# A change to a kernel

A Trainium2 kernel in Tile for eight cores. Each change is traced through the code before it is run; then its result is given, and at the end why.

## The reference

~~~python
import numpy as np
import jax
import jax.numpy as jnp
def _softmax(x, axis=-1):
    return jax.nn.softmax(x, axis=axis)
def _gelu(x):
    return jax.nn.gelu(x, approximate=True)
def _silu(x):
    return jax.nn.silu(x)
def _sigmoid(x):
    return jax.nn.sigmoid(x)
def _layernorm(x, axis=-1, eps=1e-5):
    m = jnp.mean(x, axis=axis, keepdims=True)
    v = jnp.var(x, axis=axis, keepdims=True)
    return (x - m) / jnp.sqrt(v + eps)
def _scatter_add(tgt, idx, src, axis=0):
    return tgt.at[idx].add(src)
def _segment_sum(src, seg, n):
    return jax.ops.segment_sum(src, seg, n)
kernel_name = 'mk_rec_standalone_d1_rec_724ae1'
def setup_float32(seed: int = 0):
    np.random.seed(seed)
    _w = jnp.asarray
    def _rec_inputs():
        import jax
        import jax.numpy as jnp
        _rk = jax.random.key(0)
        r_feature_emb = 7.22013e-05 + 1.00017 * jax.random.normal(jax.random.fold_in(_rk, 1), (4096, 32, 64), jnp.float32)
        return r_feature_emb
    r_feature_emb = _rec_inputs()
    def _L0_rec_setup():
        import jax, jax.numpy as jnp
        import numpy as np
        from itertools import combinations
        NUM_FIELDS = 32
        EMBED = 64
        PAIRS = np.array(list(combinations(range(NUM_FIELDS), 2)), dtype=np.int32)
        key = jax.random.key(0)
        k1, k2 = jax.random.split(key)
        feature_emb = jax.random.normal(k1, (4096, NUM_FIELDS, EMBED), dtype=jnp.float32)
        W = jax.random.normal(k2, (PAIRS.shape[0], EMBED, EMBED), dtype=jnp.float32) * (1.0 / np.sqrt(EMBED))
        return {'feature_emb': feature_emb, 'W': W}
    _L0_rec_all = _L0_rec_setup()
    _L0_rec_in = {k: v for k, v in _L0_rec_all.items() if k in ('W', )}
    del _L0_rec_all
    return {
        "r_feature_emb": r_feature_emb,
        "L0_rec_W": _L0_rec_in["W"],
    }
def reference_float32(r_feature_emb, L0_rec_W):
    import jax
    import jax.numpy as jnp
    def _L0_rec_ref(feature_emb, W):
        import jax, jax.numpy as jnp
        import numpy as np
        from itertools import combinations
        NUM_FIELDS = 32
        EMBED = 64
        PAIRS = np.array(list(combinations(range(NUM_FIELDS), 2)), dtype=np.int32)
        idx_i = jnp.asarray(PAIRS[:, 0])
        idx_j = jnp.asarray(PAIRS[:, 1])
        v_i = feature_emb[:, idx_i, :]
        v_j = feature_emb[:, idx_j, :]
        proj = jnp.einsum('bpe,pfe->bpf', v_i, W)
        return proj * v_j
    y = _L0_rec_ref(r_feature_emb, L0_rec_W)
    return y
_drawn_inputs = setup_float32
def setup_float32(seed=0):
    import zlib
    import numpy as np
    out = dict(_drawn_inputs(seed))
    spreads = {}
    factors = {}
    for name, (base, spread) in spreads.items():
        noise = np.random.default_rng([zlib.crc32(name.encode()), seed]).standard_normal(out[name].shape)
        drawn = base * np.exp(spread * noise) if base else spread * noise
        out[name] = jnp.asarray(drawn.astype(out[name].dtype))
    for name, factor in factors.items():
        out[name] = (out[name] * factor).astype(out[name].dtype)
    return out
def setup_inputs():
    return {k: jnp.asarray(v).astype(jnp.bfloat16) for k, v in setup_float32(0).items()}
def reference(**inputs):
    out = reference_float32(**{k: v.astype(jnp.float32) for k, v in inputs.items()})
    return jax.tree.map(lambda v: v.astype(jnp.bfloat16), out)
~~~

## The kernel

This version passes the check below.

~~~python
from contextlib import ExitStack
from concourse import bass, mybir
from concourse.libnrt import PhysicalAddress, get_dma_mask_from_physical, logical_to_physical_core_id
from concourse.masks import make_identity
NF = 32
E = 64
NP = 496
CP = 32
SUB = 8
HEAD = 2 * SUB
NEAR = HEAD + 1
NT = 4
NB = 3
LAG = 2
GROUPS = [list(range(8))]
OPENING = [(1, 2), (4, 5, 6), (3, 7)]
STEADY = [(1, 2, 5, 6), (3, 7, 4)]
LENDER = 4
FAR_LENDERS = (4, 5)
BORROWERS = (0, 1)
SIBLING = 1
FAR_ROUND = 2
BF = mybir.dt.bfloat16
F32 = mybir.dt.float32
ENG = mybir.EngineType
OFF = [i * (NF - 1) - i * (i - 1) // 2 for i in range(NF)]
def input_shard_spec():
    return {}
def segments(p0, p1):
    out = []
    for i in range(NF - 1):
        lo, hi = max(p0, OFF[i]), min(p1, OFF[i] + NF - 1 - i)
        if lo < hi:
            out.append((i, lo, hi, i + 1 + lo - OFF[i]))
    return out
def chip_cores(arm):
    me = arm.logical % 8
    return me, [logical_to_physical_core_id(arm.logical - me + r, arm.node_id_4) for r in range(8)]
def kernel(tc, ins, outs):
    nc = tc.nc
    x = ins["r_feature_emb"].rearrange("(h t b) f e -> h t b (f e)", t=NT, b=128)
    w = ins["L0_rec_W"].rearrange("p f e -> (p f) e")
    out = outs[0].rearrange("(k t b) p f -> k t b (p f)", b=128, t=NT)
    chunks = [(0, HEAD)] + [(p, p + CP) for p in range(HEAD, NP, CP)]
    rounds = [(c, t) for c in range(len(chunks)) for t in range(NT)]
    with (
        tc.sbuf_pool(name="const", bufs=1) as const,
        tc.sbuf_pool(name="wt", bufs=2) as wt_pool,
        tc.sbuf_pool(name="xt", bufs=4) as xt_pool,
        tc.sbuf_pool(name="stage", bufs=6) as st_pool,
        tc.sbuf_pool(name="slots", bufs=1) as sl_pool,
        tc.psum_pool(name="pt", bufs=2) as pt_pool,
        tc.psum_pool(name="pm", bufs=3) as pm_pool,
        tc.manual_schedule(engines={ENG.SP, ENG.PE, ENG.Activation, ENG.DVE, ENG.Pool}),
        ExitStack() as stack,
    ):
        slots = [[None] + [sl_pool.tile([128, CP * E], BF, name=f"slot{b}_{p}") for p in range(1, 8)] for b in range(NB)]
        wns = [const.tile([128, (b - a) // SUB, 4, E], BF, name=f"wn{a}") for a, b in chunks]
        far = const.tile([128, NT, (NF - NEAR) * E], BF, name="far")
        cc = stack.enter_context(
            tc.collective(
                replica_groups=GROUPS,
                shared_outs=[s[:] for sl in slots for s in sl[1:]] + [wn[:] for wn in wns[1:]] + [far[:]],
                sems=3 + NB + len(OPENING) + (NB - 1) * len(STEADY),
                alternate_barrier_sems=True,
            )
        )
        books, done, credit, pool = cc.sems[0], cc.sems[1:3], cc.sems[3 : 3 + NB], cc.sems[3 + NB :]
        landed = [[pool.pop() for _ in (STEADY if b else OPENING)] for b in range(NB)]
        def arrivals(rnd):
            return STEADY if rnd else OPENING
        warm = const.tile([128, 1], BF, name="warm")
        nc.vector.memset(warm[:], 0.0)
        nc.scalar.copy(warm[:], warm[:])
        ident = const.tile([128, 128], BF, name="ident")
        make_identity(nc, ident[:])
        xs = [const.tile([128, NEAR * E], BF, name=f"x{t}") for t in range(NT)]
        near = NEAR * E
        first = (SUB + 1) * E
        share = NT // len(FAR_LENDERS)
        loan_x = const.tile([128, share, (NF - NEAR) * E], BF, name="loan_x")
        def load_w(c, **kw):
            p0, p1 = chunks[c]
            src = w[p0 * E : p1 * E, :].rearrange("(u q s) e -> q u (s e)", q=128, s=4)
            nc.sync.dma_start(out=wns[c][:].rearrange("q u s e -> q u (s e)"), in_=src, **kw)
        def load_far(h):
            nc.sync.dma_start(out=far[:], in_=x[h][:, :, near:].rearrange("t b c -> b t c"))
        def load_x(h, t, a, b):
            nc.sync.dma_start(out=xs[t][:, a:b], in_=x[h, t][:, a:b])
        def field(t, i, n=1):
            src, lo = (xs[t][:], i) if i < NEAR else (far[:, t, :], i - NEAR)
            return src[:, lo * E : (lo + n) * E]
        load_w(0)
        for arm in tc.SwitchCoreId([ENG.SP], n=128):
            h = arm.logical % 8
            load_x(h, 0, 0, first)
            load_x(h, 0, first, near)
            for t in range(1, NT):
                load_x(h, t, 0, near)
            if h in FAR_LENDERS:
                u = share * FAR_LENDERS.index(h)
                nc.sync.dma_start(
                    out=loan_x[:], in_=x[SIBLING, u : u + share, :, near:].rearrange("t b c -> b t c")
                )
            elif h == 0:
                load_far(h)
        pid = nc.sync.partition_id()
        root = pid == 0
        reader = pid > BORROWERS[-1]
        load_w(1, cond=reader)
        def flip_w(c, wt, u, m, copies):
            ps = pt_pool.tile([E, 8, 128], BF, name="ps")
            for k in range(m):
                for s in range(4):
                    nc.tensor.transpose(ps[:, 4 * k + s, :], wns[c][:, u + k, s, :], ident[:])
            for k in range(m):
                copies[k](
                    wt[:, (u + k) * 512 : (u + k + 1) * 512].rearrange("e (q s) -> e q s", s=4),
                    ps[:, 4 * k : 4 * k + 4, :].rearrange("e s q -> e q s"),
                )
        def flip_x(c, t, copy):
            fields = [i for i, *_ in segments(*chunks[c])]
            ps = pt_pool.tile([E, 8, 128], BF, name="ps")
            xt = xt_pool.tile([E, 8, 128], BF, name="xt")
            for k, i in enumerate(fields):
                nc.tensor.transpose(ps[:, k, :], field(t, i), ident[:])
            copy(xt[:, : len(fields), :], ps[:, : len(fields), :])
            return xt, fields[0]
        def project(c, xt, i0, wt, pm, h, b):
            p0, p1 = chunks[c]
            for i, lo, hi, j in segments(b, b + SUB):
                nc.tensor.matmul(
                    pm[:, (lo - h) * E : (hi - h) * E],
                    xt[:, i - i0, :],
                    wt[:, (lo - p0) * E : (hi - p0) * E],
                    start=True,
                    stop=True,
                )
        def scale(c, t, st, pm, h, a, b):
            p0, p1 = chunks[c]
            for i, lo, hi, j in segments(a, b):
                cut = min(max(lo + NEAR - j, lo), hi)
                for u, v in ((lo, cut), (cut, hi)):
                    if u < v:
                        nc.vector.tensor_mul(
                            st[:, (u - p0) * E : (v - p0) * E],
                            pm[:, (u - h) * E : (v - h) * E],
                            field(t, j + u - lo, v - u),
                        )
        def store(k, c, t, src, a, b):
            p0, p1 = chunks[c]
            nc.sync.dma_start(
                out=out[k, t][:, a * E : b * E], in_=src[:, (a - p0) * E : (b - p0) * E], cond=root
            )
        stages = []
        def loan(rnd, q):
            c = rnd // NT + 1
            due = rnd % NT == 2 if q else rnd == 0 or rnd > NT and rnd % NT == 1
            return c if due and c < len(chunks) else None
        def lendings(rnd, me):
            sends = []
            for q in BORROWERS:
                c = loan(rnd, q)
                if c and me == LENDER:
                    sends.append((q, wns[c][:], wns[c][:]))
            if rnd == FAR_ROUND and me in FAR_LENDERS:
                u = share * FAR_LENDERS.index(me)
                sends.append((SIBLING, far[:, u : u + share, :], loan_x[:]))
            return sends
        def settle(rnd):
            for arm in tc.SwitchCoreId([ENG.Pool], n=128):
                me, phys = chip_cores(arm)
                if me:
                    used = [stages[rnd][:]]
                    n = get_dma_mask_from_physical(arm.pa.phys, phys[0]).bit_count()
                    for q, _, src in lendings(rnd, me):
                        used.append(src)
                        n += get_dma_mask_from_physical(arm.pa.phys, phys[q]).bit_count()
                    cc.wait_inc(done[rnd % 2], n, acquire_for_writing=used, block_collective=True)
                elif rnd >= NB:
                    cc.wait_inc(done[rnd % 2], 7, block_collective=True)
        def exchange(rnd):
            c, t = rounds[rnd]
            p0, p1 = chunks[c]
            cols = (p1 - p0) * E
            buf = rnd % NB
            sl = slots[buf]
            st = stages[rnd]
            lent = loan(rnd, 0)
            for arm in tc.SwitchCoreId([ENG.Pool], n=128):
                me, phys = chip_cores(arm)
                def path(r):
                    to = PhysicalAddress.from_phys(phys[r], node_id=arm.node_id_4)
                    return to, get_dma_mask_from_physical(arm.pa.phys, phys[r])
                to, mask = path(0 if me else 1)
                late = loan(rnd - 1, SIBLING) if rnd else None
                if me == SIBLING and late:
                    lenders = [p for p in range(8) for _ in lendings(rnd - 1, p)]
                    n = sum(get_dma_mask_from_physical(phys[p], phys[me]).bit_count() for p in lenders)
                    got = [wns[late][:]] + ([far[:]] if rnd - 1 == FAR_ROUND else [])
                    cc.wait_inc(books, n, acquire=got, block_collective=True)
                if me:
                    (group,) = [g for g, who in enumerate(arrivals(rnd)) if me in who]
                    if rnd >= NB:
                        cc.wait_inc(credit[buf], 1, block_collective=True)
                    cc.remote_dma(
                        sl[me][:, :cols],
                        st[:, :cols],
                        remote_sem=landed[buf][group],
                        local_sem=done[rnd % 2],
                        dma_engine_mask=mask,
                        pid=to.pnc,
                        routing_id=to.rid,
                    )
                    for q, dst, src in lendings(rnd, me):
                        to, mask = path(q)
                        cc.remote_dma(
                            dst,
                            src,
                            remote_sem=books if q else landed[buf][group],
                            local_sem=done[rnd % 2],
                            dma_engine_mask=mask,
                            pid=to.pnc,
                            routing_id=to.rid,
                        )
                else:
                    if rnd >= NB:
                        signals, free = [], 0xFFFF
                        for p in range(1, 8):
                            to, mask = path(p)
                            bit = mask & free & -(mask & free)
                            free &= ~bit
                            signals.append(
                                bass.RemoteDMATransfer(
                                    srcs=[],
                                    dsts=[bass.Dst(None, rid=to.rid, pnc=to.pnc, write_sem=credit[buf].sem)],
                                    dma_engine_mask=bit,
                                )
                            )
                        nc.gpsimd.clobber_nop([nc.gpsimd.lower_ap(s[:]) for s in sl[1:]])
                        cc.remote_dma_fused(signals, local_sem=done[rnd % 2])
                    elif rnd == 0:
                        cc.wait_entry_barrier(synchronizes=[])
                    for g, who in enumerate(arrivals(rnd)):
                        n = sum(
                            get_dma_mask_from_physical(phys[p], phys[0]).bit_count() * (2 if lent and p == LENDER else 1)
                            for p in who
                        )
                        got = [sl[p][:] for p in who] + ([wns[lent][:]] if lent and LENDER in who else [])
                        cc.wait_inc(landed[buf][g], n, acquire=got)
        def drain(rnd, who):
            c, t = rounds[rnd]
            for p in who:
                store(p, c, t, slots[rnd % NB][p], *chunks[c])
        near_peers, *others = OPENING
        order = {1: [(0, near_peers)], 3: [(1, who) for who in STEADY] + [(2, STEADY[0])], 4: [(2, STEADY[1])]}
        for k in range(3, len(rounds)):
            order.setdefault(min(k + LAG, len(rounds) - 1), []).extend((k, who) for who in arrivals(k))
        wt = None
        pieces = [0, 1, *range(len(rounds) - 6, len(rounds))]
        for rnd, (c, t) in enumerate(rounds):
            p0, p1 = chunks[c]
            n = (p1 - p0) // SUB
            if rnd == 0:
                wt = wt_pool.tile([E, CP * E], BF, name="wt")
                flip_w(c, wt, 0, 1, [nc.scalar.copy])
                flips = [flip_x(c, t, nc.vector.tensor_copy)]
                flip_w(c, wt, 1, 1, [nc.vector.tensor_copy])
            elif t == 0:
                wt = wt_pool.tile([E, CP * E], BF, name="wt")
                for u in range(0, n, 2):
                    flip_w(c, wt, u, 2, [nc.scalar.copy] * 2)
            if 0 < rnd < len(rounds) - 1:
                flips.append(flip_x(*rounds[rnd + 1], nc.scalar.copy))
            xt, i0 = flips[rnd]
            st = st_pool.tile([128, CP * E], BF, name="st")
            stages.append(st)
            step = 2 * SUB if c else SUB
            for h in range(p0, p1, step):
                pm = pm_pool.tile([128, 2 * SUB * E], F32, name="pm")
                for b in range(h, h + step, SUB):
                    project(c, xt, i0, wt, pm, h, b)
                if rnd == 0 and h == p0:
                    flips.append(flip_x(*rounds[1], nc.scalar.copy))
                scale(c, t, st, pm, h, h, h + step)
                if rnd in pieces:
                    store(0, c, t, st, h, h + step)
            if rnd not in pieces:
                store(0, c, t, st, p0, p1)
            if rnd >= 2:
                settle(rnd - 2)
            if rnd == NB:
                for who in others:
                    drain(0, who)
            exchange(rnd)
            if rnd == 2:
                for arm in tc.SwitchCoreId([ENG.SP], n=128):
                    h = arm.logical % 8
                    if h not in BORROWERS:
                        load_far(h)
            if 2 <= rnd - 1 < len(chunks):
                load_w(rnd - 1, cond=reader)
            for k, who in order.get(rnd, ()):
                drain(k, who)
        for k in range(len(rounds) - 2, len(rounds)):
            settle(k)
~~~

## The check

Each version is built for the chip and then run in the instruction-level simulator with its race detector on. The run must end, and the outputs must be finite and agree with the reference within bounds. A version can fail by a data race, a semaphore race, a deadlock, NaN or inf, wrong values, a read of memory that it has not written, or a refusal by the build. The simulator fills memory that was never written with NaN and refuses most reads of bytes that still belong to an earlier tile. Tile gives a tile its slot at its first write; tiles of one tag take their slots in the order in which the code first writes them, while other ready work may be reordered; a deadlock over slots is found when the kernel is built. The race detector takes semaphore waits and drains, with what follows from them, as order. Queue order serves between TensorE's matmuls and transposes, except in the row-tile case below; on another engine it does not order a compute instruction's write after an earlier compute instruction's read, whatever the distance. It also counts as data races, when nothing orders them, two engines on one PSUM bank and 32-partition quadrant, reads included; two matmuls from different row tiles of one tiling mode into one bank and quadrant; and two Pool instructions in which different Q7 cores both read or both write the same 16 partitions, the cores being counted from each operand's start partition. A wait on an engine's compute instruction covers its earlier compute instructions. Most reads of SBUF or PSUM bytes last written under another tensor's name are refused, padding included.

## Change 1, to the kernel above

~~~diff
--- before.py
+++ after.py
@@ -97,12 +97,7 @@
             load_x(h, 0, first, near)
             for t in range(1, NT):
                 load_x(h, t, 0, near)
-            if h in FAR_LENDERS:
-                u = share * FAR_LENDERS.index(h)
-                nc.sync.dma_start(
-                    out=loan_x[:], in_=x[SIBLING, u : u + share, :, near:].rearrange("t b c -> b t c")
-                )
-            elif h == 0:
+            if h == 0:
                 load_far(h)
         pid = nc.sync.partition_id()
         root = pid == 0
@@ -167,6 +162,17 @@
                 u = share * FAR_LENDERS.index(me)
                 sends.append((SIBLING, far[:, u : u + share, :], loan_x[:]))
             return sends
+        def receive(rnd):
+            late = loan(rnd, SIBLING)
+            if not late:
+                return
+            for arm in tc.SwitchCoreId([ENG.Pool], n=128):
+                me, phys = chip_cores(arm)
+                if me == SIBLING:
+                    lenders = [p for p in range(8) for _ in lendings(rnd, p)]
+                    n = sum(get_dma_mask_from_physical(phys[p], phys[me]).bit_count() for p in lenders)
+                    got = [wns[late][:]] + ([far[:]] if rnd == FAR_ROUND else [])
+                    cc.wait_inc(books, n, acquire=got, block_collective=True)
         def settle(rnd):
             for arm in tc.SwitchCoreId([ENG.Pool], n=128):
                 me, phys = chip_cores(arm)
@@ -193,12 +199,6 @@
                     to = PhysicalAddress.from_phys(phys[r], node_id=arm.node_id_4)
                     return to, get_dma_mask_from_physical(arm.pa.phys, phys[r])
                 to, mask = path(0 if me else 1)
-                late = loan(rnd - 1, SIBLING) if rnd else None
-                if me == SIBLING and late:
-                    lenders = [p for p in range(8) for _ in lendings(rnd - 1, p)]
-                    n = sum(get_dma_mask_from_physical(phys[p], phys[me]).bit_count() for p in lenders)
-                    got = [wns[late][:]] + ([far[:]] if rnd - 1 == FAR_ROUND else [])
-                    cc.wait_inc(books, n, acquire=got, block_collective=True)
                 if me:
                     (group,) = [g for g, who in enumerate(arrivals(rnd)) if me in who]
                     if rnd >= NB:
@@ -287,17 +287,24 @@
                     store(0, c, t, st, h, h + step)
             if rnd not in pieces:
                 store(0, c, t, st, p0, p1)
+            if rnd == 2:
+                for arm in tc.SwitchCoreId([ENG.SP], n=128):
+                    h = arm.logical % 8
+                    if h in FAR_LENDERS:
+                        u = share * FAR_LENDERS.index(h)
+                        nc.sync.dma_start(
+                            out=loan_x[:], in_=x[SIBLING, u : u + share, :, near:].rearrange("t b c -> b t c")
+                        )
+                    if h not in BORROWERS:
+                        load_far(h)
             if rnd >= 2:
                 settle(rnd - 2)
+            if rnd:
+                receive(rnd - 1)
             if rnd == NB:
                 for who in others:
                     drain(0, who)
             exchange(rnd)
-            if rnd == 2:
-                for arm in tc.SwitchCoreId([ENG.SP], n=128):
-                    h = arm.logical % 8
-                    if h not in BORROWERS:
-                        load_far(h)
             if 2 <= rnd - 1 < len(chunks):
                 load_w(rnd - 1, cond=reader)
             for k, who in order.get(rnd, ()):
~~~

### Trace

1. The hunks, in order.
 - Start-up SP switch: the `loan_x` load leaves arms 4 and 5. `elif h == 0` becomes `if h == 0` for `load_far`.
 - New `receive(rnd)`: a Pool switch holding the `books` wait, acquiring `wns[late]` and, after round 2, `far`.
 - `exchange`: the same wait is removed.
 - Main loop: at round 2 the SP switch (now `loan_x` plus `far`) sits before `settle(0)` and `exchange(2)` instead of after `exchange(2)`. `receive(rnd - 1)` is called after `settle(rnd - 2)` and before the `rnd == NB` drains.
 - No shape, pool, tag, PSUM bank or semaphore count changes.

2. Start-up arms. The old test was `if h in FAR_LENDERS ... elif h == 0`. Since 0 is not in (4, 5), `if h == 0` selects the same arm. Core 0 still fills `far` at the start. Cores 2 to 7 fill it at round 2 through `if h not in BORROWERS`. Core 1 is filled remotely. Every core keeps exactly one writer of its own `far`.

3. Who writes `loan_x` before its first read? The only reader is `sends.append((SIBLING, far[:, u : u + share, :], loan_x[:]))`, under `rnd == FAR_ROUND`, so `exchange(2)` on cores 4 and 5. The loop at round 2 now emits: the store of round 2, the SP switch with the `loan_x` load, `settle(0)`, `receive(1)`, `exchange(2)`. The write precedes the read in traced order, so the remote send's `src` has a read-after-write dependence on this load, and Tile emits the wait on the DMA's semaphore. Had the load stood after `exchange(2)`, the send would have read memory that was never written; it does not.
 The shape is [128, 2, 15*64] from `x[SIBLING, u : u + 2, :, near:]`, with u = 0 for core 4 and 2 for core 5. That equals `far[:, u : u + 2, :]`. Closed.

4. Is `loan_x` touched by something that the move reorders? `settle(0)` uses `lendings(0, me)`, which for core 4 holds only `wns[1]` (`loan(0, 0)` is 1). `settle(2)`, at round 4, lists `loan_x` in `acquire_for_writing` after the send. No later write exists. The destination's name and bytes are unchanged, and both DMAs come from SP, are HBM to SBUF and carry no cast. Closed.

5. Does the earlier `load_far` conflict with the remote write into `far`? The send on cores 4 and 5 names `far` as destination but addresses core 1, because `path(q)` with q = 1 gives its `pnc`. Core 1 is in `BORROWERS` and never runs `load_far`, so its bytes are written only by the two lenders, u = 0:2 and 2:4, disjoint. On core 4 the local `far` is written by its own DMA.
 If the builder also records the send's `dst` as a local write, the order is now `load_far`, then send. The send waits for the load, and a reader waiting on the send has the load behind it. If it does not record it, readers wait on `load_far` directly. Either reading leaves the load ordered.

6. First read of `far`. Chunk 0 is pairs 0..15, i = 0, j = 1..16, all below NEAR = 17. Chunk 1 starts at round 4 with pairs 16..30 at i = 0, j = 17..31, so `scale` reads `far` there. The transposes emitted at round 3 for round 4 use fields 0 and 1, which lie in `xs`. Round-2 loads on cores 2 to 7 are traced two rounds before that read. On core 1 `receive(2)` acquires `far` at round 3. The write of core 0 is at the start. All three cases precede round 4.

7. Does `receive` keep the wait's rounds and counts? `loan(rnd, 1)` is due at rnd % 4 == 2, that is 2, 6, ..., 58, with c = 1, 2, ..., 15. At rnd = 62, c = 16 fails `c < len(chunks)` (16 chunks). So waits fall at rounds 3, 7, ..., 59, as `loan(rnd - 1, SIBLING)` gave. For round 2, `lenders` is [4, 4, 5]: core 4 sends `wns[1]` and a half of `far`, core 5 the other half. n adds the mask bits of those three. For round 6 it is [4]. The increments from `remote_sem=books if q` match.
 All names that `receive` uses (among them `loan`, `lendings`, `chip_cores`, `books`) are bound before its first call.

8. Can `books` now be met by later increments? On core 1 the Pool order is `settle(1)`, `receive(2)`, `exchange(3)`, and the wait still precedes that core's round-3 send. Core 4 reaches its round-6 lending after a credit that core 0 sends in `exchange(6)`. Core 0 gets there only after `exchange(5)` has seen core 1's round-5 arrival, hence after core 1's wait at round 3. The round-6 increments cannot reach an unfinished round-3 wait. The pattern repeats every four rounds.
 The `done` semaphores: `settle(rnd - 2)` still precedes `exchange(rnd)`, with the same counts. Closed.

9. The drains at round 3. `receive(2)` is now emitted before `drain(0, others)`. The drains are SP stores of `slots[0][4..6]` and `[3, 7]`; `receive` acquires `wns[1]` and `far`. The buffers are disjoint, and the acquisition of round-0 slots was in `exchange(0)`. The credit for reusing `slots[0]` is signalled in `exchange(3)`, still after those drains, where `clobber_nop` names the slots. The ordering is intact.

10. A deadlock? On core 4, Pool in `exchange(2)` now depends on SP having reached the round-2 load. Ahead of it on SP stand start-up loads, stores of rounds 0 to 2 (needing DVE's `scale`) and the round-0 drain of `near_peers`, emitted at round 1 and needing at most Pool's `exchange(0)`. None needs Pool's `exchange(2)`. `settle(0)` waits only for this core's round-0 and lent transfers. Stage tiles number 6, so round 2 takes a fresh one.
 Core 1 waits at round 3 for cores 4 and 5 at round 2, which needs no credit (`rnd >= NB` starts at 3) and nothing from core 1's round 3. Core 0's `exchange(2)` waits on all peers' round-2 arrivals, none of which needs core 0's round-2 output. No cycle.

11. Does moving `load_far` ahead of `exchange(2)` make it wait on or hold anything new? Earlier accesses to `far` are the collective's declaration and core 0's load; no engine reads it yet. The Trainium skill's DMA page says two DMAs on one queue are not ordered in completion; the two added neighbours write different tiles, `loan_x` and `far`, and only read x, so no order is needed between them. `load_w(1, cond=reader)` for `wns[1]` stays at the start.
 Empty arms arise in the new Pool switch for seven cores, but an arm with nothing in it is also what `settle(0)` traces for core 0.

12. Weighing. No fault was met. The riskiest new access is the send of `loan_x` in `exchange(2)`, now close behind its load. It closes on the SP switch being placed before `exchange(rnd)` and on the tracked dependence from that DMA. The `books` wait keeps its place before `exchange(3)` on Pool. The unseen part is how Tile balances semaphores over arms with unequal DMA counts (2, 1 or 0). The forecast is a pass.

Verdict before the run: it passes the check (chance of passing: 88 in 100).

### Result

The version passed the check.

## Why change 1 passed

A near version read memory that it had not written, or went out of bounds:

~~~text
concourse.bass_interp.WorkerFailure: Worker process crashed during simulation: 5 (exit code 1), 6 (exit code 1)
Worker 5 raised RuntimeError: Attempt to read data for sbuf tensor loan_x_171 (id: 50) accessed memory that's uninitialized
(The other workers' errors are in this exception's `raised`, and on stderr.)
~~~

From that version to this one:

~~~diff
--- before.py
+++ after.py
@@ -288,12 +288,4 @@
             if rnd not in pieces:
                 store(0, c, t, st, p0, p1)
-            if rnd >= 2:
-                settle(rnd - 2)
-            if rnd:
-                receive(rnd - 1)
-            if rnd == NB:
-                for who in others:
-                    drain(0, who)
-            exchange(rnd)
             if rnd == 2:
                 for arm in tc.SwitchCoreId([ENG.SP], n=128):
@@ -306,4 +298,12 @@
                     if h not in BORROWERS:
                         load_far(h)
+            if rnd >= 2:
+                settle(rnd - 2)
+            if rnd:
+                receive(rnd - 1)
+            if rnd == NB:
+                for who in others:
+                    drain(0, who)
+            exchange(rnd)
             if 2 <= rnd - 1 < len(chunks):
                 load_w(rnd - 1, cond=reader)
~~~

The move takes the `loan_x` load from start-up into round 2, so the place most easily broken is the send in `exchange(2)`: `sends.append((SIBLING, far[:, u : u + share, :], loan_x[:]))` on cores 4 and 5. In the passing version the SP switch under `if rnd == 2:` stands before `exchange(rnd)`. The load is therefore traced first, and the send's read of `loan_x` depends on that DMA.

The near version differs only in that `settle`, `receive`, the drains and `exchange(rnd)` stand before that switch. There the round-2 send is traced with no earlier writer of `loan_x`; a load traced later cannot be what it waits for. The run stopped with `loan_x_171` "uninitialized" on worker 5. The message does not say which core a worker is; the two crashed workers, 5 and 6, match in number the two `FAR_LENDERS`, cores 4 and 5. The message does not show worker 6's error or name the reading instruction; the send is the only reader of `loan_x` in the code.

The rule, from the code and the message: a dependence runs from a write to a read traced after it. The `books` wait keeps `block_collective=True` and still precedes `exchange(rnd)`, so by the settled rule on `wait_inc` it remains a Pool wait that holds core 1's later sends.

On a chip. No chip run of this version is shown, and a pass in the simulator leaves that open.

The trace in hindsight. Step 3 decided it: it found the one reader of `loan_x`, placed the load before it, and named the read of never-written memory that the other order would give. Step 7's counts recount correctly: waits at rounds 3, 7, ..., 59, and lenders [4, 4, 5] for round 2.

Step 8 is false in "Core 0 gets there only after `exchange(5)` has seen core 1's round-5 arrival": core 0's `cc.wait_inc(landed[buf][g], n, acquire=got)` has no `block_collective`, so it itself holds no engine; later accesses to those buffers wait. The conclusion stands by another path: before the credit of `exchange(6)`, `clobber_nop` names `slots[0]`, whose round-3 drains are traced at round 5 and need core 1's round-3 send, which Pool issues after the `books` wait.

Step 10's "Core 0's `exchange(2)` waits on all peers' round-2 arrivals" is false for the same reason, and fewer waits on Pool leave its finding of no cycle intact. Step 2's "exactly one writer" is false for core 1, whose `far` is filled in two disjoint halves by cores 4 and 5, as step 5 says.

Step 12's doubt about arms with unequal DMA counts rested on the unseen builder; the pass settles it for this version, in line with the rule that the join pads the other arms.

To carry over. When a load is moved from start-up to just before its use, check that its line is traced before the remote send that reads the buffer, on each core arm that sends it.
